# DLRM tower: index loads split by half block, pair loads deferred one block, and the MLP of the previous block re-interleaved on all engines

A Trainium2 kernel in raw Bass, reviewed for correctness before it was run.

## The reference

~~~python
import numpy as np
import jax
import jax.numpy as jnp
def _softmax(x, axis=-1):
    return jax.nn.softmax(x, axis=axis)
def _gelu(x):
    return jax.nn.gelu(x, approximate=True)
def _silu(x):
    return jax.nn.silu(x)
def _sigmoid(x):
    return jax.nn.sigmoid(x)
def _layernorm(x, axis=-1, eps=1e-05):
    m = jnp.mean(x, axis=axis, keepdims=True)
    v = jnp.var(x, axis=axis, keepdims=True)
    return (x - m) / jnp.sqrt(v + eps)
def _scatter_add(tgt, idx, src, axis=0):
    return tgt.at[idx].add(src)
def _segment_sum(src, seg, n):
    return jax.ops.segment_sum(src, seg, n)
kernel_name = 'mk_dlrm_tower_d1_rec_r8_6264ca'
def setup_inputs(seed: int=0):
    np.random.seed(seed)
    _w = jnp.asarray
    def _rec_inputs():
        import jax
        import jax.numpy as jnp
        _tk = jax.random.key(seed)
        dense_ctx = jax.random.normal(jax.random.fold_in(_tk, 190), (2048, 16), jnp.float32)
        ids = jnp.stack([jax.random.randint(jax.random.fold_in(_tk, 200 + f), (2048,), 0, v, jnp.int32) for f, v in enumerate([12500, 1250, 1250, 12500, 12500, 1250, 1250, 1000, 1000, 12500, 125000, 1250, 12500, 12500, 12500, 12500, 1000, 1000, 1000, 1000, 1250, 1000, 1000, 1250, 1000, 1250, 1000])], axis=1)
        tbl_0 = 0.05 * jax.random.normal(jax.random.fold_in(_tk, 500 + 0), (12500, 128), jnp.float32)
        tbl_1 = 0.05 * jax.random.normal(jax.random.fold_in(_tk, 500 + 1), (1250, 128), jnp.float32)
        tbl_2 = 0.05 * jax.random.normal(jax.random.fold_in(_tk, 500 + 2), (1250, 128), jnp.float32)
        tbl_3 = 0.05 * jax.random.normal(jax.random.fold_in(_tk, 500 + 3), (12500, 128), jnp.float32)
        tbl_4 = 0.05 * jax.random.normal(jax.random.fold_in(_tk, 500 + 4), (12500, 128), jnp.float32)
        tbl_5 = 0.05 * jax.random.normal(jax.random.fold_in(_tk, 500 + 5), (1250, 128), jnp.float32)
        tbl_6 = 0.05 * jax.random.normal(jax.random.fold_in(_tk, 500 + 6), (1250, 128), jnp.float32)
        tbl_7 = 0.05 * jax.random.normal(jax.random.fold_in(_tk, 500 + 7), (1000, 128), jnp.float32)
        tbl_8 = 0.05 * jax.random.normal(jax.random.fold_in(_tk, 500 + 8), (1000, 128), jnp.float32)
        tbl_9 = 0.05 * jax.random.normal(jax.random.fold_in(_tk, 500 + 9), (12500, 128), jnp.float32)
        tbl_10 = 0.05 * jax.random.normal(jax.random.fold_in(_tk, 500 + 10), (125000, 128), jnp.float32)
        tbl_11 = 0.05 * jax.random.normal(jax.random.fold_in(_tk, 500 + 11), (1250, 128), jnp.float32)
        tbl_12 = 0.05 * jax.random.normal(jax.random.fold_in(_tk, 500 + 12), (12500, 128), jnp.float32)
        tbl_13 = 0.05 * jax.random.normal(jax.random.fold_in(_tk, 500 + 13), (12500, 128), jnp.float32)
        tbl_14 = 0.05 * jax.random.normal(jax.random.fold_in(_tk, 500 + 14), (12500, 128), jnp.float32)
        tbl_15 = 0.05 * jax.random.normal(jax.random.fold_in(_tk, 500 + 15), (12500, 128), jnp.float32)
        tbl_16 = 0.05 * jax.random.normal(jax.random.fold_in(_tk, 500 + 16), (1000, 128), jnp.float32)
        tbl_17 = 0.05 * jax.random.normal(jax.random.fold_in(_tk, 500 + 17), (1000, 128), jnp.float32)
        tbl_18 = 0.05 * jax.random.normal(jax.random.fold_in(_tk, 500 + 18), (1000, 128), jnp.float32)
        tbl_19 = 0.05 * jax.random.normal(jax.random.fold_in(_tk, 500 + 19), (1000, 128), jnp.float32)
        tbl_20 = 0.05 * jax.random.normal(jax.random.fold_in(_tk, 500 + 20), (1250, 128), jnp.float32)
        tbl_21 = 0.05 * jax.random.normal(jax.random.fold_in(_tk, 500 + 21), (1000, 128), jnp.float32)
        tbl_22 = 0.05 * jax.random.normal(jax.random.fold_in(_tk, 500 + 22), (1000, 128), jnp.float32)
        tbl_23 = 0.05 * jax.random.normal(jax.random.fold_in(_tk, 500 + 23), (1250, 128), jnp.float32)
        tbl_24 = 0.05 * jax.random.normal(jax.random.fold_in(_tk, 500 + 24), (1000, 128), jnp.float32)
        tbl_25 = 0.05 * jax.random.normal(jax.random.fold_in(_tk, 500 + 25), (1250, 128), jnp.float32)
        tbl_26 = 0.05 * jax.random.normal(jax.random.fold_in(_tk, 500 + 26), (1000, 128), jnp.float32)
        _rk = jax.random.fold_in(_tk, 7)
        W_top1 = 0.0521996 * jax.random.normal(jax.random.fold_in(_tk, 801), (367, 512), jnp.float32)
        W_top2 = 0.0441942 * jax.random.normal(jax.random.fold_in(_tk, 802), (512, 256), jnp.float32)
        W_top3 = 0.0625 * jax.random.normal(jax.random.fold_in(_tk, 803), (256, 1), jnp.float32)
        b_top1 = jnp.zeros((512,), jnp.float32)
        b_top2 = jnp.zeros((256,), jnp.float32)
        return (dense_ctx, ids, tbl_0, tbl_1, tbl_2, tbl_3, tbl_4, tbl_5, tbl_6, tbl_7, tbl_8, tbl_9, tbl_10, tbl_11, tbl_12, tbl_13, tbl_14, tbl_15, tbl_16, tbl_17, tbl_18, tbl_19, tbl_20, tbl_21, tbl_22, tbl_23, tbl_24, tbl_25, tbl_26, W_top1, b_top1, W_top2, b_top2, W_top3)
    dense_ctx, ids, tbl_0, tbl_1, tbl_2, tbl_3, tbl_4, tbl_5, tbl_6, tbl_7, tbl_8, tbl_9, tbl_10, tbl_11, tbl_12, tbl_13, tbl_14, tbl_15, tbl_16, tbl_17, tbl_18, tbl_19, tbl_20, tbl_21, tbl_22, tbl_23, tbl_24, tbl_25, tbl_26, W_top1, b_top1, W_top2, b_top2, W_top3 = _rec_inputs()
    def _L0_rec_setup():
        import jax, jax.numpy as jnp
        import numpy as np
        B, F, D = (2048, 27, 128)
        _TRIL_I, _TRIL_J = np.tril_indices(F, k=-1)
        key = jax.random.key(seed)
        features = jax.random.normal(key, (B, F, D), dtype=jnp.float32)
        return {'features': features}
    _L0_rec_all = _L0_rec_setup()
    _L0_rec_in = {k: v for k, v in _L0_rec_all.items() if k in ()}
    del _L0_rec_all
    return {'dense_ctx': dense_ctx, 'ids': ids, 'tbl_0': tbl_0, 'tbl_1': tbl_1, 'tbl_2': tbl_2, 'tbl_3': tbl_3, 'tbl_4': tbl_4, 'tbl_5': tbl_5, 'tbl_6': tbl_6, 'tbl_7': tbl_7, 'tbl_8': tbl_8, 'tbl_9': tbl_9, 'tbl_10': tbl_10, 'tbl_11': tbl_11, 'tbl_12': tbl_12, 'tbl_13': tbl_13, 'tbl_14': tbl_14, 'tbl_15': tbl_15, 'tbl_16': tbl_16, 'tbl_17': tbl_17, 'tbl_18': tbl_18, 'tbl_19': tbl_19, 'tbl_20': tbl_20, 'tbl_21': tbl_21, 'tbl_22': tbl_22, 'tbl_23': tbl_23, 'tbl_24': tbl_24, 'tbl_25': tbl_25, 'tbl_26': tbl_26, 'W_top1': W_top1, 'b_top1': b_top1, 'W_top2': W_top2, 'b_top2': b_top2, 'W_top3': W_top3}
def reference(dense_ctx, ids, tbl_0, tbl_1, tbl_2, tbl_3, tbl_4, tbl_5, tbl_6, tbl_7, tbl_8, tbl_9, tbl_10, tbl_11, tbl_12, tbl_13, tbl_14, tbl_15, tbl_16, tbl_17, tbl_18, tbl_19, tbl_20, tbl_21, tbl_22, tbl_23, tbl_24, tbl_25, tbl_26, W_top1, b_top1, W_top2, b_top2, W_top3):
    import jax
    import jax.numpy as jnp
    def _L0_rec_ref(features):
        import jax, jax.numpy as jnp
        import numpy as np
        B, F, D = (2048, 27, 128)
        _TRIL_I, _TRIL_J = np.tril_indices(F, k=-1)
        xactions = jnp.einsum('bfd,bgd->bfg', features, features)
        activations = xactions[:, _TRIL_I, _TRIL_J]
        return activations
    e = jnp.stack([tbl_0[ids[:, 0]], tbl_1[ids[:, 1]], tbl_2[ids[:, 2]], tbl_3[ids[:, 3]], tbl_4[ids[:, 4]], tbl_5[ids[:, 5]], tbl_6[ids[:, 6]], tbl_7[ids[:, 7]], tbl_8[ids[:, 8]], tbl_9[ids[:, 9]], tbl_10[ids[:, 10]], tbl_11[ids[:, 11]], tbl_12[ids[:, 12]], tbl_13[ids[:, 13]], tbl_14[ids[:, 14]], tbl_15[ids[:, 15]], tbl_16[ids[:, 16]], tbl_17[ids[:, 17]], tbl_18[ids[:, 18]], tbl_19[ids[:, 19]], tbl_20[ids[:, 20]], tbl_21[ids[:, 21]], tbl_22[ids[:, 22]], tbl_23[ids[:, 23]], tbl_24[ids[:, 24]], tbl_25[ids[:, 25]], tbl_26[ids[:, 26]]], axis=1)
    z = _L0_rec_ref(e)
    z = z.reshape(z.shape[0], -1)
    h = jnp.concatenate([z, dense_ctx], axis=1)
    h = jnp.maximum(h @ W_top1 + b_top1, 0.0)
    h = jnp.maximum(h @ W_top2 + b_top2, 0.0)
    y = h @ W_top3
    return y
_drawn_inputs = setup_inputs
def setup_inputs(seed=0):
    import zlib
    import numpy as np
    out = dict(_drawn_inputs(seed))
    spreads = {'b_top1': (0.0, 0.1), 'b_top2': (0.0, 0.1)}
    factors = {}
    for name, (base, spread) in spreads.items():
        noise = np.random.default_rng([zlib.crc32(name.encode()), seed]).standard_normal(out[name].shape)
        drawn = base * np.exp(spread * noise) if base else spread * noise
        out[name] = jnp.asarray(drawn.astype(out[name].dtype))
    for name, factor in factors.items():
        out[name] = (out[name] * factor).astype(out[name].dtype)
    return out
~~~

## The kernel before

This version passed the check below.

~~~python
import concourse.bass as bass
from concourse import mybir
from contextlib import ExitStack
VOCAB = [12500, 1250, 1250, 12500, 12500, 1250, 1250, 1000, 1000, 12500, 125000, 1250, 12500, 12500,
         12500, 12500, 1000, 1000, 1000, 1000, 1250, 1000, 1000, 1250, 1000, 1250, 1000]
F = len(VOCAB)
D = 128
SAMPLES = 2048
DENSE = 16
H1, H2 = 512, 256
P = 128
BLOCK = 256
BLOCKS = SAMPLES // BLOCK
HALVES = BLOCK // P
CHUNKS = 8
PICKED = [f for f in range(F) if VOCAB[f] == 1000][:9]
GATHERED = [f for f in range(F) if f not in PICKED]
ROWS = 1000 // CHUNKS
PLACES = GATHERED + PICKED
NG, NP = len(GATHERED), len(PICKED)
ROWS_T = F + NP
GROUP = 3
GROUPS = NG // GROUP
TBANKS = HALVES * GROUPS
PBANKS = (NP + 1) // 2
ONEHOTS = 4
QUADS = 4
SPAN = BLOCK // QUADS
HSPAN = P // QUADS
FILL = 16
GBANKS = BLOCK // (QUADS * FILL)
RING = (F - 1) // 2
WRAPPED = F + RING
ZCHUNKS = 3
AROWS = F // ZCHUNKS
ZROWS = AROWS * RING
DROWS = [0, 5, 11]
DFROM = [0, 0, 5]
N1, N2 = H1 // P, H2 // P
def pair_rows():
    rows = []
    for c in range(ZCHUNKS):
        for k in range(1, RING + 1):
            for a in range(c * AROWS, (c + 1) * AROWS):
                i, j = PLACES[a], PLACES[(a + k) % F]
                i, j = max(i, j), min(i, j)
                rows.append(i * (i - 1) // 2 + j)
    return rows
def row_of(place, p):
    return NP + place if p else F - 1 - place
def dlrm_tower(nc, ids_g, ids_p, tables, dense_t, w1_pairs, w1_dense, b1, w2, b2, w3, out):
    f32, f32r = mybir.dt.float32, mybir.dt.float32r
    i32, f16 = mybir.dt.int32, mybir.dt.float16
    ALU = mybir.AluOpType
    ACT = mybir.ActivationFunctionType
    ctx = ExitStack()
    with ctx:
        def sb(name, shape, dt):
            return ctx.enter_context(nc.sbuf_tensor(name, shape, dt))
        def pb(name):
            return ctx.enter_context(nc.psum_tensor(name, [P, 512], f32))
        def sem(name):
            return ctx.enter_context(nc.semaphore(name))
        idx = sb("idx", [P, 2, HALVES, NG], i32)
        emb = sb("emb", [P, 2, HALVES, NG, D], f32)
        emb_t = sb("emb_t", [P, ROWS_T, BLOCK], f32)
        parts = sb("parts", [ROWS, NP, 2, CHUNKS, D], f32r)
        ids_wide = sb("ids_wide", [ROWS, 2, 2 * BLOCK], i32)
        ids_half = sb("ids_half", [ROWS, 2, 2 * BLOCK], f16)
        row_int = sb("row_int", [P, CHUNKS], i32)
        row_no = sb("row_no", [P, CHUNKS], f32)
        onehot = sb("onehot", [ROWS, ONEHOTS, 2 * BLOCK], f32r)
        ident = sb("ident", [P, P], f32)
        gram = sb("gram", [P, F, SPAN], f32)
        z = sb("z", [P, ZCHUNKS, BLOCK], f32)
        z_parts = sb("z_parts", [P, 2, ZCHUNKS, BLOCK], f32r)
        w1_parts = sb("w1_parts", [P, 2, ZCHUNKS, H1], f32r)
        w2_parts = sb("w2_parts", [P, 2, N1, H2], f32r)
        w3_sb = sb("w3_sb", [P, N2], f32)
        b1_sb = sb("b1_sb", [P, N1], f32)
        b2_sb = sb("b2_sb", [P, N2], f32)
        hid = sb("hid", [P, 2, BLOCK], f32)
        hid1_parts = sb("hid1_parts", [P, 2, N1, BLOCK], f32r)
        y_sb = sb("y_sb", [P, BLOCKS, HALVES], f32)
        stage = emb_t[0:ROWS, NP:F].rearrange("p f s -> p (f s)")
        STAGES = (F - NP) * BLOCK // (CHUNKS * D)
        w1_stage = emb_t[:, F:ROWS_T].rearrange("p f s -> p (f s)")
        w2_stage = gram[:].rearrange("p f s -> p (f s)")
        gram_dram = nc.dram_tensor("gram_dram", (2, QUADS, 32, WRAPPED, SPAN), f32, kind="Internal").ap()
        p_turn = [pb(f"p_turn{i}") for i in range(2)]
        p_pick = [pb(f"p_pick{i}") for i in range(2)]
        p_gram = [pb(f"p_gram{i}") for i in range(2)]
        p_mlp = [pb(f"p_mlp{i}") for i in range(2)]
        table_in = [sem(f"table_in{i}") for i in range(STAGES)]
        weights_in = sem("weights_in")
        idx_in = [sem(f"idx_in{i}") for i in range(2)]
        wide_in = [sem(f"wide_in{i}") for i in range(2)]
        gathers_begun = sem("gathers_begun")
        gathered = [[[sem(f"gathered{p}{h}{g}") for g in range(GROUPS)] for h in range(HALVES)]
                    for p in range(2)]
        z_in = sem("z_in")
        ident_zeroed = sem("ident_zeroed")
        ident_made = sem("ident_made")
        rows_counted = sem("rows_counted")
        rows_known = sem("rows_known")
        gram_zeroed = sem("gram_zeroed")
        table_high = sem("table_high")
        table_split = sem("table_split")
        weight_high = sem("weight_high")
        weight_split = sem("weight_split")
        ids_halved = sem("ids_halved")
        onehot_made = sem("onehot_made")
        onehot_used = sem("onehot_used")
        picked_copied = sem("picked_copied")
        turned = sem("turned")
        turned_copied = sem("turned_copied")
        gram_done = sem("gram_done")
        gram_copied = sem("gram_copied")
        gram_stored = sem("gram_stored")
        z_high = sem("z_high")
        z_split = sem("z_split")
        sum1_done = sem("sum1_done")
        hid1_out = sem("hid1_out")
        hid1_high = sem("hid1_high")
        hid1_split = sem("hid1_split")
        sum2_done = sem("sum2_done")
        hid2_out = sem("hid2_out")
        y_done = sem("y_done")
        y_copied = sem("y_copied")
        y_stored = sem("y_stored")
        WEIGHT_LOADS = ZCHUNKS + 2 + 4
        WEIGHT_PIECES = ZCHUNKS + 1
        Z_LOADS = ZCHUNKS * QUADS + 2
        ZK = [ZROWS + d for d in DROWS]
        def before(b, p, u):
            return b - 1, 1 - p, (u + p - 1)
        def after(b, p, u):
            return b + 1, 1 - p, (u + p)
        def embeddings(p, place, n, sample, samples):
            step = row_of(1, p) - row_of(0, p)
            return bass.AP(emb_t, row_of(place, p) * BLOCK + sample,
                           [[ROWS_T * BLOCK, P], [step * BLOCK, n]] + ([[1, samples]] if samples > 1 else []))
        def is_(b, n):
            return isinstance(b, int) and b == n
        def blocks(eng, step):
            step(0, 0, 0)
            with eng.Fori(0, BLOCKS // 2 - 1) as i:
                step(i * 2 + 1, 1, i)
                step(i * 2 + 2, 0, i + 1)
            step(BLOCKS - 1, 1, BLOCKS // 2 - 1)
        def tables_of(w):
            return range(2 * w, min(2 * w + 2, NP))
        GROUP_PAIRS = [range(g, g + 2) for g in range(0, GROUPS, 2)]
        block = ctx.enter_context(nc.Block())
        @block.sync
        def _(sp):
            def load_idx(b, p):
                sp.dma_start(idx[:, p], ids_g[bass.ds(b, 1)].rearrange("o p h g -> (o p) h g"))\
                    .then_inc(idx_in[p], 16)
            def load_wide(b, p, w):
                n = len(tables_of(w))
                sp.dma_start(ids_wide[:, (p + w) % 2, 0:n * BLOCK],
                             ids_p[bass.ds(b, 1), 2 * w:2 * w + n].rearrange("o n s -> o (n s)")
                             .broadcast_to([ROWS, n * BLOCK])).then_inc(wide_in[(p + w) % 2], 16)
            def load_table(n):
                if n >= STAGES:
                    sp.wait_ge(table_split, n - STAGES + 1)
                sp.dma_start(stage[:, n % STAGES * CHUNKS * D:(n % STAGES + 1) * CHUNKS * D],
                             tables[PICKED[n]].rearrange("(p c) d -> p (c d)", c=CHUNKS))\
                    .then_inc(table_in[n % STAGES], 16)
            load_idx(0, 0)
            load_idx(1, 1)
            for w in range(PBANKS):
                if w >= 2:
                    sp.wait_ge(ids_halved, w - 1)
                load_wide(0, 0, w)
                for n in tables_of(w):
                    load_table(n)
            for c in range(ZCHUNKS):
                sp.dma_start(w1_stage[0:ZROWS, c * H1:(c + 1) * H1], w1_pairs[c * ZROWS:(c + 1) * ZROWS, :])\
                    .then_inc(weights_in, 16)
                if DROWS[c]:
                    sp.dma_start(w1_stage[ZROWS:ZK[c], c * H1:(c + 1) * H1],
                                 w1_dense[DFROM[c]:DFROM[c] + DROWS[c], :]).then_inc(weights_in, 16)
            sp.dma_start(w2_stage[:, 0:N1 * H2].rearrange("p (k n) -> p k n", k=N1),
                         w2.rearrange("(k p) n -> p k n", p=P)).then_inc(weights_in, 16)
            with nc.allow_non_contiguous_dma(reason="small vectors, one value per partition"):
                sp.dma_start(w3_sb[:], w3.rearrange("(k p) o -> p (k o)", p=P)).then_inc(weights_in, 16)
                sp.dma_start(b1_sb[:], b1.rearrange("(k p) -> p k", p=P)).then_inc(weights_in, 16)
                sp.dma_start(b2_sb[:], b2.rearrange("(k p) -> p k", p=P)).then_inc(weights_in, 16)
            for w in range(2):
                sp.wait_ge(ids_halved, PBANKS + w - 1)
                load_wide(1, 1, w)
            def step(b, p, u):
                if not is_(b, BLOCKS - 1):
                    for w in range(2, PBANKS + 2):
                        sp.wait_ge(ids_halved, (b + 1) * PBANKS + (w - 1))
                        if w < PBANKS:
                            load_wide(b + 1, 1 - p, w)
                        else:
                            load_wide(b + 2, p, w - PBANKS)
                    sp.wait_ge(turned, (b + 1) * TBANKS)
                    load_idx(b + 2, p)
                sp.wait_ge(gram_copied, (b + 1) * GBANKS)
                rows = gram_dram[p].rearrange("q a b s -> (q a) b s")
                sp.dma_start(rows[:, 0:F], gram[:]).then_inc(gram_stored, 16)
                sp.dma_start(rows[:, F:WRAPPED], gram[:, 0:RING]).then_inc(gram_stored, 16)
                sp.wait_ge(gram_stored, (b + 1) * 32)
                if is_(b, BLOCKS - 1):
                    sp.wait_ge(z_split, b * ZCHUNKS)
                for c in range(ZCHUNKS):
                    for q in range(QUADS):
                        a = c * AROWS
                        at = a if p else F - 1 - a
                        step = WRAPPED if p else -WRAPPED
                        pairs = bass.AP(gram_dram.tensor,
                                        (((p * QUADS + q) * 32 + at) * WRAPPED + a + 1) * SPAN,
                                        [[SPAN, RING], [(step + 1) * SPAN, AROWS], [1, SPAN]])
                        sp.dma_start(z[0:ZROWS, c, q * SPAN:(q + 1) * SPAN], pairs).then_inc(z_in, 16)
                    if DROWS[c]:
                        sp.dma_start(z[ZROWS:ZK[c], c],
                                     dense_t[DFROM[c]:DFROM[c] + DROWS[c], bass.ds(b, 1), :]
                                     .rearrange("d o s -> d (o s)")).then_inc(z_in, 16)
            blocks(sp, step)
            sp.wait_ge(idx_in[0], 16 * (BLOCKS // 2 + 1))
            for w in range(2):
                sp.wait_ge(wide_in[w], 16 * (BLOCKS * PBANKS // 2 + 1))
            sp.wait_ge(y_copied, BLOCKS + 1)
            sp.dma_start(out, y_sb[:].rearrange("p b h -> p (b h)")).then_inc(y_stored, 16)
            sp.wait_ge(y_stored, 16)
        @block.gpsimd
        def _(pool):
            pool.iota(row_int[:], pattern=[[1, CHUNKS]], base=0, channel_multiplier=CHUNKS)\
                .then_inc(rows_counted, 1)
            pool.memset(ident[:], 0.0).then_inc(ident_zeroed, 1)
            pool.wait_ge(ident_zeroed, 1)
            pool.affine_select(out=ident[:], in_=ident[:], compare_op=ALU.not_equal, fill=1.0, base=0,
                               pattern=[[-1, P]], channel_multiplier=1).then_inc(ident_made, 1)
            def step(b, p, u):
                pool.wait_ge(idx_in[p], (u + 1) * 16)
                pool.sem_inc(gathers_begun, 1)
                for h in range(HALVES):
                    for g in range(NG):
                        pool.indirect_dma_start(
                            emb[:, p, h, g], None, tables[GATHERED[g]],
                            bass.IndirectOffsetOnAxis(idx[:, p, h, g:g + 1], 0),
                        ).then_inc(gathered[p][h][g // GROUP], 16)
            blocks(pool, step)
        @block.tensor
        def _(pe):
            def turn(b, p, u, h, groups):
                for g in groups:
                    r = h * GROUPS + g
                    pe.wait_ge(gathered[p][h][g], (u + 1) * (16 * GROUP))
                    if not (is_(b, 0) and r < 2):
                        pe.wait_ge(turned_copied, b * TBANKS + (r - 1))
                    for k in range(GROUP):
                        last = pe.transpose(p_turn[r % 2][:, k * P:(k + 1) * P],
                                            emb[:, p, h, g * GROUP + k], ident[:])
                    last.then_inc(turned, 1)
            def grams(b, p, h):
                pe.wait_ge(turned_copied, b * TBANKS + (h + 1) * GROUPS)
                if h == 0:
                    pe.wait_ge(picked_copied, (b + 1) * PBANKS)
                for part in range(HSPAN // FILL):
                    v = h * (HSPAN // FILL) + part
                    if not (is_(b, 0) and v < 2):
                        pe.wait_ge(gram_copied, b * GBANKS + (v - 1))
                    for k in range(FILL):
                        for q in range(QUADS):
                            s = h * P + q * HSPAN + part * FILL + k
                            e = emb_t[:, 0 if p == 0 else NP:F if p == 0 else ROWS_T, s]
                            last = pe.matmul(p_gram[v % 2][32 * q:32 * q + F, k * F:(k + 1) * F],
                                             e, e, start=True, stop=True)
                    last.then_inc(gram_done, 1)
            def pick(b, p, u, w):
                if is_(b, 0):
                    pe.wait_ge(table_split, tables_of(w)[-1] + 1)
                if not (is_(b, 0) and w < 2):
                    pe.wait_ge(picked_copied, b * PBANKS + (w - 1))
                for c in range(CHUNKS):
                    pe.wait_ge(onehot_made, b * (CHUNKS * PBANKS) + (CHUNKS * w + c + 1))
                    for n in tables_of(w):
                        cols = slice(n % 2 * BLOCK, (n % 2 + 1) * BLOCK)
                        for part in range(2):
                            last = pe.matmul(p_pick[(p + w) % 2][:, cols], parts[:, n, part, c],
                                             onehot[:, c % ONEHOTS, cols],
                                             start=c == 0 and part == 0 and n % 2 == 0,
                                             stop=c == CHUNKS - 1 and part == 1, skip_group_check=True)
                    last.then_inc(onehot_used, 1)
            def layer1(b, p, u):
                pe.wait_ge(z_split, (b + 1) * ZCHUNKS)
                for n in range(N1):
                    if n == 0:
                        pe.wait_ge(y_copied, b + 1)
                    elif n >= 2:
                        pe.wait_ge(hid1_out, b * N1 + (n - 1))
                    for c in range(ZCHUNKS):
                        for wp, zp in ((0, 0), (0, 1), (1, 0)):
                            last = pe.matmul(p_mlp[n % 2][:, 0:BLOCK],
                                             w1_parts[0:ZK[c], wp, c, n * P:(n + 1) * P],
                                             z_parts[0:ZK[c], zp, c], start=c == 0 and wp == zp == 0,
                                             stop=c == ZCHUNKS - 1 and wp == 1)
                    last.then_inc(sum1_done, 1)
            def layer2(b):
                pe.wait_ge(hid1_split, (b + 1) * N1)
                for m in range(N2):
                    for n in range(N1):
                        for wp, hp in ((0, 0), (0, 1), (1, 0)):
                            last = pe.matmul(p_mlp[m][:, 0:BLOCK], w2_parts[:, wp, n, m * P:(m + 1) * P],
                                             hid1_parts[:, hp, n], start=n == 0 and wp == hp == 0,
                                             stop=n == N1 - 1 and wp == 1)
                    last.then_inc(sum2_done, 1)
            def layer3(b):
                pe.wait_ge(hid2_out, (b + 1) * N2)
                for s in range(HALVES):
                    for m in range(N2):
                        last = pe.matmul(p_mlp[0][:, s:s + 1], hid[:, m, s * P:(s + 1) * P],
                                         w3_sb[:, m:m + 1], start=m == 0, stop=m == N2 - 1)
                last.then_inc(y_done, 1)
            def step(b, p, u):
                nxt, old = after(b, p, u), before(b, p, u)
                if is_(b, BLOCKS - 1):
                    for h in range(HALVES):
                        turn(b, p, u, h, range(GROUPS))
                        grams(b, p, h)
                    layer1(*old)
                    layer2(old[0])
                    layer3(old[0])
                    return
                has_old = not is_(b, 0)
                for k in range(3):
                    turn(b, p, u, 0, GROUP_PAIRS[k])
                    pick(*nxt, k)
                grams(b, p, 0)
                if has_old:
                    layer1(*old)
                turn(b, p, u, 1, GROUP_PAIRS[0])
                if has_old:
                    layer2(old[0])
                pick(*nxt, 3)
                turn(b, p, u, 1, GROUP_PAIRS[1])
                if has_old:
                    layer3(old[0])
                pick(*nxt, 4)
                turn(b, p, u, 1, GROUP_PAIRS[2])
                grams(b, p, 1)
            pe.wait_ge(ident_made, 1)
            pe.wait_ge(gram_zeroed, 1)
            for w in range(PBANKS):
                pick(0, 0, 0, w)
            pe.wait_ge(weight_split, WEIGHT_PIECES)
            blocks(pe, step)
            layer1(BLOCKS - 1, 1, 0)
            layer2(BLOCKS - 1)
            layer3(BLOCKS - 1)
        @block.scalar
        def _(act):
            def halve_ids(b, p, u, w):
                cols = slice(0, len(tables_of(w)) * BLOCK)
                s = (p + w) % 2
                act.wait_ge(wide_in[s], u * (16 * PBANKS) + 16 * ((PBANKS * p + w) // 2 + 1))
                act.activation(ids_half[:, s, cols], ids_wide[:, s, cols], ACT.Copy).then_inc(ids_halved, 1)
            def copy_picked(b, p, w):
                n = tables_of(w)
                act.wait_ge(onehot_used, b * (CHUNKS * PBANKS) + CHUNKS * (w + 1))
                act.activation(embeddings(p, NG + n[0], len(n), 0, BLOCK),
                               p_pick[(p + w) % 2][:, 0:len(n) * BLOCK].rearrange("p (n s) -> p n s", s=BLOCK),
                               ACT.Copy).then_inc(picked_copied, 1)
            def copy_turned(b, p, h, groups):
                for g in groups:
                    r = h * GROUPS + g
                    act.wait_ge(turned, b * TBANKS + (r + 1))
                    act.activation(embeddings(p, g * GROUP, GROUP, h * P, P),
                                   p_turn[r % 2][:, 0:GROUP * P].rearrange("p (k s) -> p k s", k=GROUP),
                                   ACT.Copy).then_inc(turned_copied, 1)
            def copy_gram(b, p, h):
                for part in range(HSPAN // FILL):
                    v = h * (HSPAN // FILL) + part
                    act.wait_ge(gram_done, b * GBANKS + (v + 1))
                    if v == 0 and not is_(b, 0):
                        act.wait_ge(gram_stored, b * 32)
                    columns = bass.AP(gram, (0 if p else F - 1) * SPAN + v * FILL,
                                      [[F * SPAN, P], [SPAN if p else -SPAN, F], [1, FILL]])
                    act.activation(columns, p_gram[v % 2][:, 0:FILL * F].rearrange("p (k f) -> p f k", f=F),
                                   ACT.Copy)\
                        .then_inc(gram_copied, 1)
            def high_of_z(b):
                act.wait_ge(z_in, (b + 1) * (16 * Z_LOADS))
                if is_(b, BLOCKS - 1):
                    act.wait_ge(sum1_done, b * N1)
                for c in range(ZCHUNKS):
                    act.activation(z_parts[0:ZK[c], 0, c], z[0:ZK[c], c], ACT.Copy).then_inc(z_high, 1)
            def layer1_out(b):
                for n in range(N1):
                    act.wait_ge(sum1_done, b * N1 + (n + 1))
                    if n >= 2:
                        act.wait_ge(hid1_split, b * N1 + (n - 1))
                    act.activation(hid[:, n % 2], p_mlp[n % 2][:, 0:BLOCK], ACT.Relu, bias=b1_sb[:, n:n + 1])\
                        .then_inc(hid1_out, 1)
                    act.wait_ge(hid1_out, b * N1 + (n + 1))
                    act.activation(hid1_parts[:, 0, n], hid[:, n % 2], ACT.Copy).then_inc(hid1_high, 1)
            def layer2_out(b):
                for m in range(N2):
                    act.wait_ge(sum2_done, b * N2 + (m + 1))
                    act.activation(hid[:, m], p_mlp[m][:, 0:BLOCK], ACT.Relu, bias=b2_sb[:, m:m + 1])\
                        .then_inc(hid2_out, 1)
            for w in range(PBANKS):
                for n in tables_of(w):
                    act.wait_ge(table_in[n % STAGES], 16 * (n // STAGES + 1))
                    act.activation(parts[:, n, 0].rearrange("p c d -> p (c d)"),
                                   stage[:, n % STAGES * CHUNKS * D:(n % STAGES + 1) * CHUNKS * D], ACT.Copy)\
                        .then_inc(table_high, 1)
                    if n == 2 * w:
                        if w >= 2:
                            copy_picked(0, 0, w - 2)
                        halve_ids(0, 0, 0, w)
            act.wait_ge(weights_in, 16 * WEIGHT_LOADS)
            for c in range(ZCHUNKS):
                act.activation(w1_parts[0:ZK[c], 0, c], w1_stage[0:ZK[c], c * H1:(c + 1) * H1], ACT.Copy)\
                    .then_inc(weight_high, 1)
            act.activation(w2_parts[:, 0].rearrange("p k n -> p (k n)"), w2_stage[:, 0:N1 * H2], ACT.Copy)\
                .then_inc(weight_high, 1)
            for w in range(PBANKS - 2, PBANKS):
                copy_picked(0, 0, w)
            act.wait_ge(table_split, NP)
            act.wait_ge(weight_split, WEIGHT_PIECES)
            def step(b, p, u):
                nxt, old = after(b, p, u), before(b, p, u)
                if is_(b, BLOCKS - 1):
                    for h in range(HALVES):
                        copy_turned(b, p, h, range(GROUPS))
                        copy_gram(b, p, h)
                    high_of_z(old[0])
                    layer1_out(old[0])
                    layer2_out(old[0])
                    return
                has_old = not is_(b, 0)
                halve_ids(*nxt, 0)
                for k in range(3):
                    copy_turned(b, p, 0, GROUP_PAIRS[k])
                    if k == 0:
                        halve_ids(*nxt, 1)
                    copy_picked(nxt[0], nxt[1], k)
                    halve_ids(*nxt, k + 2)
                copy_gram(b, p, 0)
                if has_old:
                    high_of_z(old[0])
                    layer1_out(old[0])
                copy_turned(b, p, 1, GROUP_PAIRS[0])
                if has_old:
                    layer2_out(old[0])
                copy_picked(nxt[0], nxt[1], 3)
                copy_turned(b, p, 1, GROUP_PAIRS[1])
                copy_picked(nxt[0], nxt[1], 4)
                copy_turned(b, p, 1, GROUP_PAIRS[2])
                copy_gram(b, p, 1)
            blocks(act, step)
            high_of_z(BLOCKS - 1)
            layer1_out(BLOCKS - 1)
            layer2_out(BLOCKS - 1)
        @block.vector
        def _(dve):
            def make(b, p, w, chunks):
                cols = slice(0, len(tables_of(w)) * BLOCK)
                if chunks[0] == 0:
                    dve.wait_ge(ids_halved, b * PBANKS + (w + 1))
                for c in chunks:
                    if not (is_(b, 0) and w == 0 and c < ONEHOTS):
                        dve.wait_ge(onehot_used, b * (CHUNKS * PBANKS) + (CHUNKS * w + c - ONEHOTS + 1))
                    dve.tensor_scalar(onehot[:, c % ONEHOTS, cols], ids_half[:, (p + w) % 2, cols],
                                      row_no[0:ROWS, c:c + 1], None, ALU.is_equal).then_inc(onehot_made, 1)
            early, late = range(0, ONEHOTS), range(ONEHOTS, CHUNKS)
            def low_of_z(b):
                dve.wait_ge(z_high, (b + 1) * ZCHUNKS)
                for c in range(ZCHUNKS):
                    dve.tensor_tensor(z_parts[0:ZK[c], 1, c], z[0:ZK[c], c],
                                      z_parts[0:ZK[c], 0, c].bitcast(f32), ALU.subtract).then_inc(z_split, 1)
            def low_of_hid1(b):
                for n in range(N1):
                    dve.wait_ge(hid1_high, b * N1 + (n + 1))
                    dve.tensor_tensor(hid1_parts[:, 1, n], hid[:, n % 2], hid1_parts[:, 0, n].bitcast(f32),
                                      ALU.subtract).then_inc(hid1_split, 1)
            def copy_y(b):
                dve.wait_ge(y_done, b + 1)
                dve.tensor_copy(y_sb[:, bass.ds(b, 1)].rearrange("p o h -> p (o h)"),
                                p_mlp[0][:, 0:HALVES]).then_inc(y_copied, 1)
            dve.memset(y_sb[:], 0.0).then_inc(y_copied, 1)
            dve.memset(p_gram[0][:], 0.0)
            dve.memset(p_gram[1][:], 0.0).then_inc(gram_zeroed, 1)
            dve.wait_ge(rows_counted, 1)
            dve.tensor_copy(row_no[:], row_int[:]).then_inc(rows_known, 1)
            dve.wait_ge(rows_known, 1)
            for w in range(PBANKS):
                for n in tables_of(w):
                    dve.wait_ge(table_high, n + 1)
                    dve.tensor_tensor(parts[:, n, 1].rearrange("p c d -> p (c d)"),
                                      stage[:, n % STAGES * CHUNKS * D:(n % STAGES + 1) * CHUNKS * D],
                                      parts[:, n, 0].rearrange("p c d -> p (c d)").bitcast(f32),
                                      ALU.subtract).then_inc(table_split, 1)
                make(0, 0, w, range(CHUNKS))
            dve.wait_ge(weight_high, WEIGHT_PIECES)
            for c in range(ZCHUNKS):
                dve.tensor_tensor(w1_parts[0:ZK[c], 1, c], w1_stage[0:ZK[c], c * H1:(c + 1) * H1],
                                  w1_parts[0:ZK[c], 0, c].bitcast(f32), ALU.subtract).then_inc(weight_split, 1)
            dve.tensor_tensor(w2_parts[:, 1].rearrange("p k n -> p (k n)"), w2_stage[:, 0:N1 * H2],
                              w2_parts[:, 0].rearrange("p k n -> p (k n)").bitcast(f32),
                              ALU.subtract).then_inc(weight_split, 1)
            def step(b, p, u):
                nxt, nxt_p, _ = after(b, p, u)
                old, _, _ = before(b, p, u)
                more, has_old = not is_(b, BLOCKS - 1), not is_(b, 0)
                if more:
                    for w in range(3):
                        make(nxt, nxt_p, w, range(CHUNKS))
                    make(nxt, nxt_p, 3, early)
                if has_old:
                    low_of_z(old)
                    low_of_hid1(old)
                if more:
                    make(nxt, nxt_p, 3, late)
                    make(nxt, nxt_p, 4, early)
                if has_old:
                    copy_y(old)
                if more:
                    make(nxt, nxt_p, 4, late)
            blocks(dve, step)
            low_of_z(BLOCKS - 1)
            low_of_hid1(BLOCKS - 1)
            copy_y(BLOCKS - 1)
def kernel(**inputs):
    import numpy as _np
    import concourse.bacc as _bacc
    from concourse import mybir as _mybir
    from concourse.bass_utils import run_bass_kernel_spmd as _run
    nc = _bacc.Bacc("TRN2", target_bir_lowering=False, num_devices=1)
    given = {n: _np.asarray(a) for n, a in inputs.items()}
    padded = _np.concatenate([given["ids"], _np.zeros((BLOCK, F), given["ids"].dtype)])
    laid = {
        "ids_g": padded[:, GATHERED].reshape(BLOCKS + 1, HALVES, P, NG).transpose(0, 2, 1, 3),
        "ids_p": padded[:, PICKED].reshape(BLOCKS + 1, BLOCK, NP).transpose(0, 2, 1),
        "dense_t": given["dense_ctx"].reshape(BLOCKS, HALVES, QUADS, HSPAN, DENSE)
        .transpose(4, 0, 2, 1, 3).reshape(DENSE, BLOCKS, BLOCK),
        "w1_pairs": given["W_top1"][pair_rows()],
        "w1_dense": given["W_top1"][F * (F - 1) // 2:],
        "b1": given["b_top1"], "w2": given["W_top2"], "b2": given["b_top2"], "w3": given["W_top3"],
    }
    laid |= {f"tbl_{f}": given[f"tbl_{f}"] for f in range(F)}
    arrays, ap = {}, {}
    for name, a in laid.items():
        a = _np.ascontiguousarray(a)
        arrays[f"in_{name}"] = a
        ap[name] = nc.dram_tensor(f"in_{name}", a.shape, _mybir.dt.from_np(a.dtype), kind="ExternalInput").ap()
    out = nc.dram_tensor("out_y", (P, BLOCKS * HALVES), _mybir.dt.float32, kind="ExternalOutput").ap()
    dlrm_tower(nc, ap["ids_g"], ap["ids_p"], [ap[f"tbl_{f}"] for f in range(F)], ap["dense_t"],
               ap["w1_pairs"], ap["w1_dense"], ap["b1"], ap["w2"], ap["b2"], ap["w3"], out)
    y = _run(nc, [arrays], core_ids=[0]).results[0]["out_y"]
    y = y.reshape(QUADS // HALVES, HALVES, HSPAN, BLOCKS, HALVES).transpose(3, 1, 4, 0, 2)
    return _np.ascontiguousarray(y.reshape(SAMPLES, 1))
~~~

## The change

The change lets the gathers of each half block start as soon as that half's buffers are free, by giving each half its own index load and semaphore. The pair rows of a block are now loaded from DRAM at the start of the next step, so the sync queue no longer stalls on the gram store at the end of a step. The three MLP layers of the previous block move later on the tensor, scalar and vector engines, between the turns and picks, so that their inputs are ready when each engine reaches them.

~~~diff
--- before.py
+++ after.py
@@ -92,9 +92,9 @@
         p_gram = [pb(f"p_gram{i}") for i in range(2)]
         p_mlp = [pb(f"p_mlp{i}") for i in range(2)]
         table_in = [sem(f"table_in{i}") for i in range(STAGES)]
         weights_in = sem("weights_in")
-        idx_in = [sem(f"idx_in{i}") for i in range(2)]
+        idx_in = [[sem(f"idx_in{p}{h}") for h in range(HALVES)] for p in range(2)]
         wide_in = [sem(f"wide_in{i}") for i in range(2)]
         gathers_begun = sem("gathers_begun")
         gathered = [[[sem(f"gathered{p}{h}{g}") for g in range(GROUPS)] for h in range(HALVES)]
                     for p in range(2)]
@@ -153,11 +153,11 @@
         GROUP_PAIRS = [range(g, g + 2) for g in range(0, GROUPS, 2)]
         block = ctx.enter_context(nc.Block())
         @block.sync
         def _(sp):
-            def load_idx(b, p):
-                sp.dma_start(idx[:, p], ids_g[bass.ds(b, 1)].rearrange("o p h g -> (o p) h g"))\
-                    .then_inc(idx_in[p], 16)
+            def load_idx(b, p, h):
+                sp.dma_start(idx[:, p, h], ids_g[bass.ds(b, 1), h].rearrange("o p g -> (o p) g"))\
+                    .then_inc(idx_in[p][h], 16)
             def load_wide(b, p, w):
                 n = len(tables_of(w))
                 sp.dma_start(ids_wide[:, (p + w) % 2, 0:n * BLOCK],
                              ids_p[bass.ds(b, 1), 2 * w:2 * w + n].rearrange("o n s -> o (n s)")
@@ -167,10 +167,11 @@
                     sp.wait_ge(table_split, n - STAGES + 1)
                 sp.dma_start(stage[:, n % STAGES * CHUNKS * D:(n % STAGES + 1) * CHUNKS * D],
                              tables[PICKED[n]].rearrange("(p c) d -> p (c d)", c=CHUNKS))\
                     .then_inc(table_in[n % STAGES], 16)
-            load_idx(0, 0)
-            load_idx(1, 1)
+            load_idx(0, 0, 0)
+            load_idx(0, 0, 1)
+            load_idx(1, 1, 0)
             for w in range(PBANKS):
                 if w >= 2:
                     sp.wait_ge(ids_halved, w - 1)
                 load_wide(0, 0, w)
@@ -190,25 +191,10 @@
                 sp.dma_start(b2_sb[:], b2.rearrange("(k p) -> p k", p=P)).then_inc(weights_in, 16)
             for w in range(2):
                 sp.wait_ge(ids_halved, PBANKS + w - 1)
                 load_wide(1, 1, w)
-            def step(b, p, u):
-                if not is_(b, BLOCKS - 1):
-                    for w in range(2, PBANKS + 2):
-                        sp.wait_ge(ids_halved, (b + 1) * PBANKS + (w - 1))
-                        if w < PBANKS:
-                            load_wide(b + 1, 1 - p, w)
-                        else:
-                            load_wide(b + 2, p, w - PBANKS)
-                    sp.wait_ge(turned, (b + 1) * TBANKS)
-                    load_idx(b + 2, p)
-                sp.wait_ge(gram_copied, (b + 1) * GBANKS)
-                rows = gram_dram[p].rearrange("q a b s -> (q a) b s")
-                sp.dma_start(rows[:, 0:F], gram[:]).then_inc(gram_stored, 16)
-                sp.dma_start(rows[:, F:WRAPPED], gram[:, 0:RING]).then_inc(gram_stored, 16)
+            def load_z(b, p):
                 sp.wait_ge(gram_stored, (b + 1) * 32)
-                if is_(b, BLOCKS - 1):
-                    sp.wait_ge(z_split, b * ZCHUNKS)
                 for c in range(ZCHUNKS):
                     for q in range(QUADS):
                         a = c * AROWS
                         at = a if p else F - 1 - a
@@ -220,10 +206,38 @@
                     if DROWS[c]:
                         sp.dma_start(z[ZROWS:ZK[c], c],
                                      dense_t[DFROM[c]:DFROM[c] + DROWS[c], bass.ds(b, 1), :]
                                      .rearrange("d o s -> d (o s)")).then_inc(z_in, 16)
+            def wide_ahead(b, p, w):
+                sp.wait_ge(ids_halved, (b + 1) * PBANKS + (w - 1))
+                if w < PBANKS:
+                    load_wide(b + 1, 1 - p, w)
+                else:
+                    load_wide(b + 2, p, w - PBANKS)
+            def step(b, p, u):
+                more, has_old = not is_(b, BLOCKS - 1), not is_(b, 0)
+                if more:
+                    if has_old:
+                        sp.wait_ge(turned, b * TBANKS)
+                    load_idx(b + 1, 1 - p, 1)
+                    wide_ahead(b, p, 2)
+                    wide_ahead(b, p, 3)
+                if has_old:
+                    old, old_p, _ = before(b, p, u)
+                    load_z(old, old_p)
+                if more:
+                    sp.wait_ge(turned, b * TBANKS + GROUPS)
+                    load_idx(b + 2, p, 0)
+                    for w in range(4, PBANKS + 2):
+                        wide_ahead(b, p, w)
+                sp.wait_ge(gram_copied, (b + 1) * GBANKS)
+                rows = gram_dram[p].rearrange("q a b s -> (q a) b s")
+                sp.dma_start(rows[:, 0:F], gram[:]).then_inc(gram_stored, 16)
+                sp.dma_start(rows[:, F:WRAPPED], gram[:, 0:RING]).then_inc(gram_stored, 16)
             blocks(sp, step)
-            sp.wait_ge(idx_in[0], 16 * (BLOCKS // 2 + 1))
+            sp.wait_ge(z_split, (BLOCKS - 1) * ZCHUNKS)
+            load_z(BLOCKS - 1, 1)
+            sp.wait_ge(idx_in[0][0], 16 * (BLOCKS // 2 + 1))
             for w in range(2):
                 sp.wait_ge(wide_in[w], 16 * (BLOCKS * PBANKS // 2 + 1))
             sp.wait_ge(y_copied, BLOCKS + 1)
             sp.dma_start(out, y_sb[:].rearrange("p b h -> p (b h)")).then_inc(y_stored, 16)
@@ -236,11 +250,11 @@
             pool.wait_ge(ident_zeroed, 1)
             pool.affine_select(out=ident[:], in_=ident[:], compare_op=ALU.not_equal, fill=1.0, base=0,
                                pattern=[[-1, P]], channel_multiplier=1).then_inc(ident_made, 1)
             def step(b, p, u):
-                pool.wait_ge(idx_in[p], (u + 1) * 16)
-                pool.sem_inc(gathers_begun, 1)
                 for h in range(HALVES):
+                    pool.wait_ge(idx_in[p][h], (u + 1) * 16)
+                    pool.sem_inc(gathers_begun, 1)
                     for g in range(NG):
                         pool.indirect_dma_start(
                             emb[:, p, h, g], None, tables[GATHERED[g]],
                             bass.IndirectOffsetOnAxis(idx[:, p, h, g:g + 1], 0),
@@ -332,19 +346,19 @@
                 for k in range(3):
                     turn(b, p, u, 0, GROUP_PAIRS[k])
                     pick(*nxt, k)
                 grams(b, p, 0)
+                turn(b, p, u, 1, GROUP_PAIRS[0])
+                pick(*nxt, 3)
                 if has_old:
                     layer1(*old)
-                turn(b, p, u, 1, GROUP_PAIRS[0])
+                turn(b, p, u, 1, GROUP_PAIRS[1])
                 if has_old:
                     layer2(old[0])
-                pick(*nxt, 3)
-                turn(b, p, u, 1, GROUP_PAIRS[1])
-                if has_old:
-                    layer3(old[0])
                 pick(*nxt, 4)
                 turn(b, p, u, 1, GROUP_PAIRS[2])
+                if has_old:
+                    layer3(old[0])
                 grams(b, p, 1)
             pe.wait_ge(ident_made, 1)
             pe.wait_ge(gram_zeroed, 1)
             for w in range(PBANKS):
@@ -443,16 +457,17 @@
                         halve_ids(*nxt, 1)
                     copy_picked(nxt[0], nxt[1], k)
                     halve_ids(*nxt, k + 2)
                 copy_gram(b, p, 0)
+                copy_turned(b, p, 1, GROUP_PAIRS[0])
                 if has_old:
                     high_of_z(old[0])
+                copy_picked(nxt[0], nxt[1], 3)
+                if has_old:
                     layer1_out(old[0])
-                copy_turned(b, p, 1, GROUP_PAIRS[0])
+                copy_turned(b, p, 1, GROUP_PAIRS[1])
                 if has_old:
                     layer2_out(old[0])
-                copy_picked(nxt[0], nxt[1], 3)
-                copy_turned(b, p, 1, GROUP_PAIRS[1])
                 copy_picked(nxt[0], nxt[1], 4)
                 copy_turned(b, p, 1, GROUP_PAIRS[2])
                 copy_gram(b, p, 1)
             blocks(act, step)
@@ -515,16 +530,17 @@
                         make(nxt, nxt_p, w, range(CHUNKS))
                     make(nxt, nxt_p, 3, early)
                 if has_old:
                     low_of_z(old)
-                    low_of_hid1(old)
                 if more:
                     make(nxt, nxt_p, 3, late)
                     make(nxt, nxt_p, 4, early)
                 if has_old:
-                    copy_y(old)
+                    low_of_hid1(old)
                 if more:
                     make(nxt, nxt_p, 4, late)
+                if has_old:
+                    copy_y(old)
             blocks(dve, step)
             low_of_z(BLOCKS - 1)
             low_of_hid1(BLOCKS - 1)
             copy_y(BLOCKS - 1)
@@ -536,9 +552,9 @@
     nc = _bacc.Bacc("TRN2", target_bir_lowering=False, num_devices=1)
     given = {n: _np.asarray(a) for n, a in inputs.items()}
     padded = _np.concatenate([given["ids"], _np.zeros((BLOCK, F), given["ids"].dtype)])
     laid = {
-        "ids_g": padded[:, GATHERED].reshape(BLOCKS + 1, HALVES, P, NG).transpose(0, 2, 1, 3),
+        "ids_g": padded[:, GATHERED].reshape(BLOCKS + 1, HALVES, P, NG),
         "ids_p": padded[:, PICKED].reshape(BLOCKS + 1, BLOCK, NP).transpose(0, 2, 1),
         "dense_t": given["dense_ctx"].reshape(BLOCKS, HALVES, QUADS, HSPAN, DENSE)
         .transpose(4, 0, 2, 1, 3).reshape(DENSE, BLOCKS, BLOCK),
         "w1_pairs": given["W_top1"][pair_rows()],
~~~

## The check

The check is the build for the chip, then a run in the instruction-level simulator with its race detector on. The run must end, and the outputs must be finite and agree with the reference within bounds. The ways it can end:

A. it passes
B. a data race: two accesses to the same memory (SBUF, PSUM or DRAM) that nothing orders, a PSUM bank conflict among them
C. a semaphore race: a wait that different increments can meet, or an increment or clear that is not ordered with a wait and can change what the wait sees
D. deadlock or hang: instructions wait on each other for ever, whether the build finds the cycle, the simulator stops, or the run times out
E. NaN or inf turns up in an output or on the way
F. wrong values: finite, but they differ from the reference by more than the check allows
G. a read of memory that was never written or still holds another tile's data, or an access out of bounds
H. the build refuses the kernel: no space, an operand or instruction that the hardware rules do not allow, or a check of the builder such as low-precision accumulation
I. the chip stops the program with an error

## The review, before the run

**Index buffers and `idx_in[p][h]`.** Half 0 of block b is loaded in step b-2 and half 1 in step b-1, with three loads up front.
- `idx_in[0][0]` gets blocks 0, 2, 4, 6 and 8, which is 80. This matches the closing wait `16 * (BLOCKS // 2 + 1)`. The other three semaphores get 64.
- Pool waits `(u + 1) * 16` with u = b // 2, so every wait is reachable.
- `load_idx(b + 2, p, 0)` follows `turned >= b*12 + 6`. All six half-0 groups have then been transposed, so their gathers have landed and have read `idx[:, p, 0]`.
- `load_idx(b + 1, 1 - p, 1)` follows `turned >= b*12`, which closes half 1 of block b-1.
- The same chain protects `emb[:, p, h]` and `gathered[p][h][g]`. At most one load per semaphore is in flight, so partial DMA increments cannot mix.

**Reuse of `z`.** `load_z(b-1)` in step b has no explicit wait on `z_split`.
- Step b-1 ended with `gram_copied >= b*4`. On the scalar engine the half-1 gram copies still come after `high_of_z(b-2)` and `layer1_out(b-2)`.
- Those waited for `sum1_done`, hence PE `layer1(b-2)`, hence `z_split >= (b-1)*3`. Both readers of `z` are finished.
- This covers `load_z(6)` in step 7, because step 6 is an ordinary step. `load_z(7)` has an explicit wait for 21, which is seven blocks of three.
- `z_in` rises by 14 × 16 per block, and only one batch is in flight.

**`gram` and `gram_dram`.** The scalar engine waits `gram_stored >= b*32` before it overwrites `gram`. The store of block b+2 into `gram_dram[p]` follows `gram_copied >= (b+3)*4`. The scalar engine waited for the `z_in` of block b one step earlier. In step 7 the store uses parity 1 while `load_z(6)` reads parity 0.

**Deadlock, sync queue.** Wide loads 2 and 3 need halvings 0 and 1, whose data was loaded in step b-1. The wait for `b*12 + 6` needs turned copies only through pair 1. Before those the scalar engine needs halving 2, whose load is already issued. Halving 4 needs wide load 4, which follows that wait, and nothing before the wait needs halving 4.

**Deadlock, compute engines.**
- PE runs turn(1, pair 0), pick 3, layer 1, turn pair 1, layer 2, pick 4, turn pair 2, layer 3, grams.
- ACT runs copy pair 0, high of z, copy picked 3, layer-1 out, copy pair 1, layer-2 out, copy picked 4, copy pair 2, gram copy.
- DVE runs early 3, low of z, late 3, early 4, low of hid1, late 4, copy y.
- Pick 3 stops after chunk 3 until late 3. That needs only `z_high`, which ACT raises before waiting for pick 3.
- Early 4 needs pick 3 and halving 4, both earlier in their queues.
- Layer 2 needs all of `hid1_split`, which DVE produces before it waits for pick 4. No cycle appears.

**PSUM and shared SBUF.**
- `p_mlp[0]`: layer 2 follows `hid1_split`, layer 3 follows `hid2_out`, and the next layer 1 waits `y_copied >= old + 1`.
- `p_mlp[1]` is free because PE itself waited on `hid2_out` in layer 3.
- `hid`, once it holds layer 2's output, is rewritten only after `sum1_done` of a later layer 1, which PE issues after layer 3.
- `z_parts` and `hid1_parts` are protected by last step's `sum1_done` and `sum2_done` waits.
- `ids_half` slots are still rewritten only after the matching `copy_picked`.
- `emb_t` rows shared by both parities are rewritten only after a turn that PE issues behind the previous grams.

**Layout.** `ids_g` is now [9, 2, 128, 18]. `ids_g[b, h]` gives sample h*128 + p on partition p, the same values as before. The furthest block read is 8, the padded one.

**Least trusted place.** `ids_g[bass.ds(b, 1), h].rearrange("o p g -> (o p) g")` deserves the least trust. The unit axis has stride 2*128*18 while 128 rows span 128*18, so the merge is legal only because the axis has size one. The earlier form was contiguous. A strict builder could refuse this one, though size-one axes are normally ignored.

**Numerics** are unchanged: the same matmuls and splits in the same accumulation order.

Chances: A 88%, B 3%, C 2%, D 3%, E 0.3%, F 0.7%, G 0.5%, H 2%, I 0.5%.

Forecast: A.

## The result

The version passed the check.

## An earlier try

An earlier version of this change failed with a data race:

~~~text
RaceCondition: Single-core race (core 0)
WRITE(idx) without proper synchronization with prior op READ(idx) that updates gathered000 to 16, but this WRITE only waited on gathered000 >= 0. The current op is SDMA packets on HWDGE queue of SP (qSPDynamicHW) engines 0,1,2,3,4,5,6,7,8,9,10,11,12,13,14,15 (#27 on engine 0).
Prior Instruction I-331 :  PL DMACopy out=[dt.float32@emb_set:[[9216, 128], [1, 128]]] in=[dt.float32@in_tbl_0_set:[[128, 12500], [1, 128]], dt.int32@idx_set:[[72, 128], [1, 1]], R[Pool_last_index_329]] queue=qPoolDynamic mode=Copy oob_is_err=True cce_op=AluOpType.bypass single_packet=False ant_dge_precooked=False  update:S[gathered000]+=16
Current Instruction I-90 :  SP DMACopy wait:S[rows_named]>=1 out=[dt.int32@idx_set:[[72, 128], [1, 36]]] in=[dt.int32@in_ids_g_set+9216:[[36, 128], [1, 36]]] queue=qSPDynamicHW mode=Copy oob_is_err=True cce_op=AluOpType.bypass single_packet=False ant_dge_precooked=True  update:S[idx_in0]+=16
~~~

From that version to this one:

~~~diff
--- before.py
+++ after.py
@@ -93,10 +93,9 @@
         p_mlp = [pb(f"p_mlp{i}") for i in range(2)]
         table_in = [sem(f"table_in{i}") for i in range(STAGES)]
         weights_in = sem("weights_in")
-        idx_in = [sem(f"idx_in{i}") for i in range(2)]
+        idx_in = [[sem(f"idx_in{p}{h}") for h in range(HALVES)] for p in range(2)]
         wide_in = [sem(f"wide_in{i}") for i in range(2)]
         gathers_begun = sem("gathers_begun")
-        rows_named = sem("rows_named")
         gathered = [[[sem(f"gathered{p}{h}{g}") for g in range(GROUPS)] for h in range(HALVES)]
                     for p in range(2)]
         z_in = sem("z_in")
@@ -155,9 +154,9 @@
         block = ctx.enter_context(nc.Block())
         @block.sync
         def _(sp):
-            def load_idx(b, p):
-                sp.dma_start(idx[:, p], ids_g[bass.ds(b, 1)].rearrange("o p h g -> (o p) h g"))\
-                    .then_inc(idx_in[p], 16)
+            def load_idx(b, p, h):
+                sp.dma_start(idx[:, p, h], ids_g[bass.ds(b, 1), h].rearrange("o p g -> (o p) g"))\
+                    .then_inc(idx_in[p][h], 16)
             def load_wide(b, p, w):
                 n = len(tables_of(w))
                 sp.dma_start(ids_wide[:, (p + w) % 2, 0:n * BLOCK],
@@ -169,8 +168,9 @@
                 sp.dma_start(stage[:, n % STAGES * CHUNKS * D:(n % STAGES + 1) * CHUNKS * D],
                              tables[PICKED[n]].rearrange("(p c) d -> p (c d)", c=CHUNKS))\
                     .then_inc(table_in[n % STAGES], 16)
-            load_idx(0, 0)
-            load_idx(1, 1)
+            load_idx(0, 0, 0)
+            load_idx(0, 0, 1)
+            load_idx(1, 1, 0)
             for w in range(PBANKS):
                 if w >= 2:
                     sp.wait_ge(ids_halved, w - 1)
@@ -216,14 +216,17 @@
             def step(b, p, u):
                 more, has_old = not is_(b, BLOCKS - 1), not is_(b, 0)
                 if more:
-                    sp.wait_ge(rows_named, b + 1)
-                    load_idx(b + 2, p)
+                    if has_old:
+                        sp.wait_ge(turned, b * TBANKS)
+                    load_idx(b + 1, 1 - p, 1)
                     wide_ahead(b, p, 2)
                     wide_ahead(b, p, 3)
                 if has_old:
                     old, old_p, _ = before(b, p, u)
                     load_z(old, old_p)
                 if more:
+                    sp.wait_ge(turned, b * TBANKS + GROUPS)
+                    load_idx(b + 2, p, 0)
                     for w in range(4, PBANKS + 2):
                         wide_ahead(b, p, w)
                 sp.wait_ge(gram_copied, (b + 1) * GBANKS)
@@ -233,7 +236,7 @@
             blocks(sp, step)
             sp.wait_ge(z_split, (BLOCKS - 1) * ZCHUNKS)
             load_z(BLOCKS - 1, 1)
-            sp.wait_ge(idx_in[0], 16 * (BLOCKS // 2 + 1))
+            sp.wait_ge(idx_in[0][0], 16 * (BLOCKS // 2 + 1))
             for w in range(2):
                 sp.wait_ge(wide_in[w], 16 * (BLOCKS * PBANKS // 2 + 1))
             sp.wait_ge(y_copied, BLOCKS + 1)
@@ -248,16 +251,13 @@
             pool.affine_select(out=ident[:], in_=ident[:], compare_op=ALU.not_equal, fill=1.0, base=0,
                                pattern=[[-1, P]], channel_multiplier=1).then_inc(ident_made, 1)
             def step(b, p, u):
-                pool.wait_ge(idx_in[p], (u + 1) * 16)
                 for h in range(HALVES):
-                    if not is_(b, 0):
-                        pool.wait_ge(turned, b * TBANKS + (h - 1) * GROUPS)
+                    pool.wait_ge(idx_in[p][h], (u + 1) * 16)
                     pool.sem_inc(gathers_begun, 1)
                     for g in range(NG):
                         pool.indirect_dma_start(
                             emb[:, p, h, g], None, tables[GATHERED[g]],
                             bass.IndirectOffsetOnAxis(idx[:, p, h, g:g + 1], 0),
-                            engine_sem=rows_named if h == HALVES - 1 and g == NG - 1 else None,
                         ).then_inc(gathered[p][h][g // GROUP], 16)
             blocks(pool, step)
         @block.tensor
@@ -359,7 +359,6 @@
                 if has_old:
                     layer3(old[0])
                 grams(b, p, 1)
-            pe.sem_inc(turned, TBANKS)
             pe.wait_ge(ident_made, 1)
             pe.wait_ge(gram_zeroed, 1)
             for w in range(PBANKS):
@@ -385,7 +384,7 @@
             def copy_turned(b, p, h, groups):
                 for g in groups:
                     r = h * GROUPS + g
-                    act.wait_ge(turned, (b + 1) * TBANKS + (r + 1))
+                    act.wait_ge(turned, b * TBANKS + (r + 1))
                     act.activation(embeddings(p, g * GROUP, GROUP, h * P, P),
                                    p_turn[r % 2][:, 0:GROUP * P].rearrange("p (k s) -> p k s", k=GROUP),
                                    ACT.Copy).then_inc(turned_copied, 1)
@@ -554,7 +553,7 @@
     given = {n: _np.asarray(a) for n, a in inputs.items()}
     padded = _np.concatenate([given["ids"], _np.zeros((BLOCK, F), given["ids"].dtype)])
     laid = {
-        "ids_g": padded[:, GATHERED].reshape(BLOCKS + 1, HALVES, P, NG).transpose(0, 2, 1, 3),
+        "ids_g": padded[:, GATHERED].reshape(BLOCKS + 1, HALVES, P, NG),
         "ids_p": padded[:, PICKED].reshape(BLOCKS + 1, BLOCK, NP).transpose(0, 2, 1),
         "dense_t": given["dense_ctx"].reshape(BLOCKS, HALVES, QUADS, HSPAN, DENSE)
         .transpose(4, 0, 2, 1, 3).reshape(DENSE, BLOCKS, BLOCK),
~~~

## Why

The run ended, the race detector stayed silent and the values agreed. The build therefore also accepted `ids_g[bass.ds(b, 1), h].rearrange("o p g -> (o p) g")`.

**Reuse of `idx`.** The earlier try broke here. Its message pairs a READ of `idx` by a gather from `in_tbl_0` into `emb`, which raises `gathered000`, with an SP write of `idx` that waits `rows_named>=1`.

The write reads `in_ids_g_set+9216`. A block holds 2 × 128 × 18 = 4608 indices, so this is block 2, loaded in step 0 over block 0's indices. The detector saw the write wait on `gathered000 >= 0`, so `rows_named` ordered nothing against the gather's completion.

Now `load_idx(b + 2, p, 0)` follows `sp.wait_ge(turned, b * TBANKS + GROUPS)`, which is 6 in step 0. Each `turned` increment comes after `pe.wait_ge(gathered[p][h][g], (u + 1) * (16 * GROUP))`. The six half-0 waits cover all eighteen half-0 gathers, so `idx[:, p, 0]` has been read.

Half 1 is loaded one step later, behind `sp.wait_ge(turned, b * TBANKS)`. The same chain frees `emb[:, p, h]`, because Pool gathers again only after the new index load.

**Index semaphores.** Each half has its own, with one load in flight on each. `load_idx(0, 0, 0)` and `load_idx(0, 0, 1)` are outstanding together. On one shared semaphore, partial increments of both could meet Pool's wait for 16. `idx_in[0][0]` ends at 80 (blocks 0, 2, 4, 6, 8) and matches the closing wait; the others end at 64.

**Reuse of `z` and `gram_dram`.** `load_z(b-1)` runs in step b, after step b-1 ended on `gram_copied >= b*4`. ACT's half-1 gram copies there follow `layer1_out(b-2)`, and so follow `z_split` for block b-2. Step 7 runs its gram copies before `high_of_z(6)`, so that argument fails for `load_z(BLOCKS - 1, 1)`. The explicit `sp.wait_ge(z_split, (BLOCKS - 1) * ZCHUNKS)`, 21, closes it; without it the load could overwrite block 6's rows (not run). `gram_dram[p]` is stored again only after ACT has waited for the matching `z_in`.

**Queue orders.** These have to be read together, across the queues.
- ACT runs `high_of_z(old[0])` before `copy_picked(nxt[0], nxt[1], 3)`. In DVE's queue, `low_of_z` stands before `make(nxt, nxt_p, 3, late)`, and PE's pick 3 needs that make. With the two ACT lines swapped, ACT would wait for pick 3, PE for DVE, and DVE for ACT's `z_high` (not run).
- PE runs `pick(*nxt, 3)` before `layer1(*old)`. DVE's late make of table pair 3 waits for `onehot_used` from pick 3 and stands before `low_of_hid1`. Had PE's pick 3 stayed behind `layer2`, PE would wait inside `layer1` for `hid1_out` with pick 3 behind it, while ACT (before `layer1_out`) and DVE waited for pick 3 (not run).
- SP places wide load 4 after its wait for `turned`. That wait needs the copies of turned pairs 0 and 1, which stand in ACT's queue before `halve_ids` 3 and 4. ACT needs at most halving 2 first, and its wide load is already issued.

**PSUM.** `layer3` and `copy_y` move later, but the next `layer1` still waits `y_copied >= old + 1`, so `p_mlp[0]` is free.

**Not settled.** The try and this version differ in several places at once, and a race report names only the race it found. No run isolates the split, the `turned` waits or the `ids_g` layout. What `engine_sem` marks on hardware is not shown, nor is any gain in speed.

## On a chip

The pass does not show that the earlier gathers save time on a chip: they are issued from the Pool queue, and the Trainium skill's SBUF page says a VectorE instruction in a 2-port mode locks GpSimd out of the port through which it writes descriptors. Nothing shown measures that here, and the ordering argument rests on the semaphores in the code, not on timing.

## The review in hindsight

The forecast was right. The deciding step was "All six half-0 groups have then been transposed, so their gathers have landed and have read `idx[:, p, 0]`". It follows the index reload back to the gathers' own completion semaphores, and the earlier try failed because that link was missing.

The queue-by-queue listing closed the deadlock question with real dependencies, for instance that ACT raises `z_high` "before waiting for pick 3". The separate treatment of `load_z(7)` was also needed, since the usual argument does not cover the last step.

One argument has a more direct form. For the shared `emb_t` rows the review rests, soundly, on PE order; ACT has also already waited on `gram_done` in `copy_gram` before it rewrites them. The doubt about the `rearrange` was reasonable, and the build accepted it.

## What to carry to other kernels

When an index buffer of an indirect DMA is reloaded, follow the reload's wait back to the completion semaphore of every gather that reads the buffer. A signal of another kind left the reload unordered in the earlier try. When one load is split in two and each part has its own wait, give each part its own semaphore: the skill's DMA page says that loads in flight on a shared semaphore can fill each other's count.
